# A change to a kernel

A Trainium2 kernel in raw Bass. Each change is traced through the code before it is run; then its result is given, and at the end why.

## The inputs

From the reference program:

~~~python
kernel_name = 'mk_early_fusion_embed_d1_tok_img1024_r4_b71e93'
~~~

The reference program's inputs, by name, type and shape:

~~~text
x: float32 [64, 3, 64, 64]
x_txt: int32 [64, 128]
L0_tok_W: float32 [256, 768]
L0_txt_emb0: float32 [5000, 256]
L0_txt_emb1: float32 [5000, 64]
L0_txt_emb2: float32 [40000, 16]
L0_txt_emb3: float32 [217735, 4]
L0_txt_W0: float32 [256, 256]
L0_txt_W1: float32 [256, 64]
L0_txt_W2: float32 [256, 16]
L0_txt_W3: float32 [256, 4]
L0_attn_W_in: float32 [256, 256]
L0_attn_W_router: float32 [4, 256]
L0_attn_W_kv: float32 [256, 256]
L0_attn_W_beta: float32 [128, 256]
L0_attn_b_beta: float32 [4, 32]
L0_attn_W_q: float32 [32, 256]
L0_attn_W_out: float32 [256, 32]
L0_ffn_gate_w: float32 [8, 256]
L0_ffn_down_w: float32 [8, 64, 256]
L0_ffn_down_b: float32 [8, 64]
L0_ffn_up_w: float32 [8, 256, 64]
L0_ffn_up_b: float32 [8, 256]
~~~

## The kernel

This version passes the check below. Parts that the changes do not touch are left out, as marked.

~~~python
from contextlib import ExitStack
import concourse.bass as bass
from concourse import mybir
P = 128
ALU = mybir.AluOpType
ACT = mybir.ActivationFunctionType
AX = mybir.AxisListType
F32 = mybir.dt.float32
I32 = mybir.dt.int32
U32 = mybir.dt.uint32
ds = bass.ds
EPS_LN = 1e-5
PRIMED = 1
def early_fusion_kernel(nc, patches, wtok, idx, embs, wtxt, w_in, w_proj, b_beta, w_out,
                        gate_w, w_down, w_up, up_b, iota8, out):
    IG, _, FK, GT = patches.shape
    TXT_TILES = idx.shape[1]
    B, T, D = out.shape
    DK = D // P
    NS = w_out.shape[1 - 1] // 4
    NP = w_proj.shape[2]
    TG = GT // B
    NT = GT // P
    NG = T // TG
    TG_TXT = TXT_TILES // NT
    TILES = NG * NT
    HB = 2 * NS
    OPW = 3 * HB + NS
    QO, LO = 6 * HB, 6 * HB + NS
    E = up_b.shape[0]
    C = w_down.shape[3]
    ROWS = [e.shape[0] for e in embs]
    WID = [e.shape[1] for e in embs]
    COL = [sum(WID[:i]) for i in range(5)]
    XW = COL[4]
# ... lines 36 to 42 stand in the diff
        def sb(ctx, name, shape, dt=F32):
            return ctx.enter_context(nc.sbuf_tensor(name, shape, dt))
        def sem(name):
            return whole.enter_context(nc.semaphore(name))
        ps = whole.enter_context(nc.psum_tensor("ps", [P, 8, 512], F32))
        H = sb(whole, "H", [P, TILES, D])
        scal = sb(whole, "scal", [P, T, 8])
        primed = {name: sem(name) for name in (
            "h_ps", "xnT_ps", "xcatT_ready", "p2_ps", "opb_ready", "p1_ps",
            "xpT_ready", "kss_ready", "p2_read_act", "p2_read_dve", "sq_ps", "sqq_ready",
            "state_ready", "xt_ps", "xt_read", "sum_ready",
            "opb_stored0", "opb_stored1")}
        with nc.Block() as block:
            @block.sync
            def _(sp):
                for s in primed.values():
                    sp.sem_inc(s, PRIMED)
        turns_dve, turns_pool = sem("turns_dve"), sem("turns_pool")
        ident = sb(whole, "ident", [P, P])
        fold = sb(whole, "fold", [P, B])
        sel = sb(whole, "sel", [P, 2, P])
        eps_t = sb(whole, "eps_t", [P, 1])
        with ExitStack() as ctx:
            patch_sb = sb(ctx, "patch_sb", [P, IG, FK, GT])
            wtok_sb = sb(ctx, "wtok_sb", [P, FK, D])
            wtxt_sb = sb(ctx, "wtxt_sb", [P, 3, D])
            win_sb = sb(ctx, "win_sb", [P, DK, D])
            wproj_sb = sb(ctx, "wproj_sb", [P, DK, NP])
            bb_sb = sb(ctx, "bb_sb", [P, 2, HB])
# ... lines 72 to 86 left out
            beta_in = sb(ctx, "beta_in", [P, NT, 2, HB])
            ksq = sb(ctx, "ksq", [P, NT, 2, HB])
            opb = sb(ctx, "opb", [P, 2, NT, 2, OPW])
# ... lines 90 to 102 left out
            weights_in, idx_in, patch_in = sem("weights_in"), sem("idx_in"), sem("patch_in")
            masks_step, masks_ready = sem("masks_step"), sem("masks_ready")
            idx_step, rel_ready = sem("idx_step"), sem("rel_ready")
            patch_h = sem("patch_h")
            xcat_clear, rel_staged = sem("xcat_clear"), sem("rel_staged")
            gathered = [sem(f"gathered{u}") for u in range(2)]
            xcatT_ps, xcatT_ready = sem("xcatT_ps"), primed["xcatT_ready"]
            h_ps, h_ready = primed["h_ps"], sem("h_ready")
            stats_ready, mv_ready, std_ready, rstd_ready = (sem("stats_ready"), sem("mv_ready"),
                                                            sem("std_ready"), sem("rstd_ready"))
            xn_ready, xnT_ps, xnT_ready = sem("xn_ready"), primed["xnT_ps"], sem("xnT_ready")
            p1_ps, sg_ready, xpT_ready = primed["p1_ps"], sem("sg_ready"), primed["xpT_ready"]
            p2_ps, p2_read_act, p2_read_dve = primed["p2_ps"], primed["p2_read_act"], primed["p2_read_dve"]
            ksq_ready, kss_ready, beta_in_ready = sem("ksq_ready"), primed["kss_ready"], sem("beta_in_ready")
            opb_ready = primed["opb_ready"]
            opb_stored = [primed[f"opb_stored{u}"] for u in range(2)]
            with nc.Block() as block:
                @block.sync
                def _(sp):
# ... lines 122 to 130 left out
                    def store(n, u):
                        sp.wait_ge(opb_ready, n + 1 + PRIMED)
                        for tp in range(2):
                            dst = opnd[ds(n * TG, TG)].rearrange("(j tp) h b f -> tp b j h f", tp=2)[tp]
                            for j in range(NT):
                                sp.dma_start(dst[:, j], opb[64 * tp:64 * tp + 64, u, j]).then_inc(opb_stored[u], 16)
                    with sp.Fori(0, NG // 2) as i:
                        for u in range(2):
                            store(i * 2 + u, u)
                    for u in range(2):
                        sp.wait_ge(opb_stored[u], 16 * 2 * NT * (NG // 2) + PRIMED)
                @block.gpsimd
                def _(pool):
                    nc.gpsimd.memset(ident[:], 0.0).then_inc(masks_step, 1)
# ... lines 145 to 148 left out
                    nc.gpsimd.affine_select(out=ident[:], in_=ident[:], compare_op=ALU.not_equal, fill=1.0,
# ... lines 150 to 159 left out
                    def gather(n, u, reused):
                        if reused:
                            pool.wait_ge(h_ps, n - 1 + PRIMED)
                            pool.sem_inc(turns_pool, 1)
                        nc.gpsimd.memset(xcat[:, u], 0.0).then_inc(xcat_clear, 1)
                        nc.gpsimd.tensor_copy(rel_g[:, u], rel[:, :, ds(n * NT, NT)]).then_inc(rel_staged, 1)
# ... lines 166 to 177 left out
                    with pool.Fori(1, TG_TXT // 2) as i:
# ... lines 179 to 181 left out
                def _(dve):
# ... lines 183 to 185 left out
                    for t in range(4):
                        nc.vector.tensor_scalar(below[:], idx_f[:], float(LOW[t]), float(1 << 22),
                                                ALU.is_lt, ALU.mult).then_inc(idx_step, 1)
                        dve.wait_ge(idx_step, 2 + t)
                        nc.vector.scalar_tensor_tensor(rel[:, t, :], idx_f[:], float(LOW[t]), below[:],
                                                       ALU.subtract, ALU.add).then_inc(rel_ready, 1)
                        dve.wait_ge(rel_ready, t + 1)
                    def norm_stats(n):
# ... lines 194 to 196 left out
                        for j in range(NT):
                            nc.vector.bn_stats(stats[:, j, :], H[:, ds(n * NT + j, 1), :].rearrange(
# ... lines 199 to 204 left out
                    def norm_apply(n):
# ... lines 206 to 208 left out
                        dve.wait_ge(xnT_ps, n + PRIMED)
                        for j in range(NT):
                            ins = nc.vector.tensor_scalar(
                                xn[:, j, :], H[:, ds(n * NT + j, 1), :].rearrange("p o d -> p (o d)"),
                                mv[:, j, 0:1], rstd[:, j:j + 1], ALU.subtract, ALU.mult)
                        ins.then_inc(xn_ready, 1)
                    def text_evacuate(n, j):
                        dve.wait_ge(xcatT_ps, n * NT + j + 1)
                        dve.wait_ge(h_ps, n + PRIMED)
# ... lines 218 to 221 left out
                    def group(n, text, last):
                        if not last:
# ... lines 224 to 228 left out
                        dve.wait_ge(p2_ps, n + PRIMED)
                        nc.vector.tensor_tensor(xpT[:], P1_PS, sg[:], ALU.mult).then_inc(xpT_ready, 1)
# ... lines 231 to 233 left out
                        dve.wait_ge(p2_read_act, n + 1 + PRIMED)
                        dve.wait_ge(opb_ready, n + PRIMED)
                        for h in range(2):
                            c0 = (3 * h + 2) * HB
                            nc.vector.tensor_tensor(
                                beta_in[:, :, h, :], P2_PS[:, :, c0:c0 + HB],
                                bb_sb[:, h, :].unsqueeze(1).to_broadcast([P, NT, HB]),
                                ALU.add).then_inc(beta_in_ready, 1)
# ... lines 242 to 244 left out
                        nc.vector.tensor_reduce(
                            kss[:, ds(n * NT, NT), :].rearrange("p j n -> p (j n)"),
                            ksq[:].rearrange("p j h (n i) -> p (j h n) i", n=2), AX.X,
                            ALU.add).then_inc(kss_ready, 1)
# ... lines 249 to 252 left out
                    with dve.Fori(0, TG_TXT) as n:
# ... lines 254 to 257 left out
                def _(act):
# ... lines 259 to 267 left out
                    def group(n, u, text, last):
                        act.wait_ge(xnT_ps, n + 1 + PRIMED)
                        act.wait_ge(p1_ps, n + PRIMED)
                        nc.scalar.activation(xnT[:], XNT_PS, ACT.Copy).then_inc(xnT_ready, 1)
                        if not last:
                            norm_std(n + 1)
                        act.wait_ge(p1_ps, n + 1 + PRIMED)
                        act.wait_ge(xpT_ready, n + PRIMED)
                        nc.scalar.activation(sg[:], P1_PS, ACT.Sigmoid).then_inc(sg_ready, 1)
                        act.wait_ge(p2_ps, n + 1 + PRIMED)
                        act.wait_ge(kss_ready, n + PRIMED)
                        for h in range(2):
                            nc.scalar.activation(ksq[:, :, h, :], P2_PS[:, :, 3 * h * HB:3 * h * HB + HB],
                                                 ACT.Square).then_inc(ksq_ready, 1)
                        act.wait_ge(opb_stored[u], (n - u) * (16 * NT) + PRIMED)
                        for h in range(2):
                            nc.scalar.activation(opb[:, u, :, h, 0:2 * HB],
                                                 P2_PS[:, :, 3 * h * HB:3 * h * HB + 2 * HB], ACT.Copy)
                        for h in range(2):
                            ins = nc.scalar.activation(opb[:, u, :, h, 3 * HB:OPW], P2_PS[:, :, QO:QO + NS], ACT.Copy)
                        ins.then_inc(p2_read_act, 1)
                        act.wait_ge(beta_in_ready, 2 * n + 2)
                        nc.scalar.activation(
                            opb[:, u, :, :, 2 * HB:3 * HB].rearrange("p j h f -> p (j h) f"),
                            beta_in[:].rearrange("p j h f -> p (j h) f"), ACT.Sigmoid).then_inc(opb_ready, 1)
                        if text:
                            act.wait_ge(h_ps, n + 1 + PRIMED)
                            nc.scalar.activation(H[:, ds((n + IG) * NT, NT), :], H_PS, ACT.Copy).then_inc(h_ready, 1)
                    act.wait_ge(masks_ready, 5)
                    norm_std(0)
                    with act.Fori(0, TG_TXT // 2) as i:
# ... lines 299 to 303 left out
                def _(pe):
                    pe.wait_ge(patch_in, 16 * (IG + 1))
                    for g in range(IG):
                        for j in range(NT):
                            for k in range(FK):
                                mm = nc.tensor.matmul(ps[:, 2 * g + j // 2, (j % 2) * D:(j % 2) * D + D],
                                                      patch_sb[:, g, k, j * P:(j + 1) * P], wtok_sb[:, k, :],
                                                      start=(k == 0), stop=(k == FK - 1))
                        mm.then_inc(patch_h, 1)
# ... lines 313 to 315 left out
                    def text_transpose(n, j, u):
                        pe.wait_ge(xcatT_ready, n * NT + max(j - 1, 0) + PRIMED)
                        for k, (c0, w) in enumerate(XK):
                            mm = nc.tensor.transpose(ps[0:w, 2 + j % 2, k * P:(k + 1) * P],
                                                     xcat[:, u, j, c0:c0 + w], ident[:])
                        mm.then_inc(xcatT_ps, 1)
                    def text_product(n, j):
                        pe.wait_ge(xcatT_ready, n * NT + j + 1 + PRIMED)
                        for k, (c0, w) in enumerate(XK):
                            mm = nc.tensor.matmul(ps[:, j // 2, (j % 2) * D:(j % 2) * D + D],
                                                  xcatT[0:w, j, k, :], wtxt_sb[0:w, k, :],
                                                  start=(k == 0), stop=(k == len(XK) - 1))
                        return mm
                    def group(n, u, text):
                        pe.wait_ge(xn_ready, n + 1)
                        pe.wait_ge(p2_read_act, n + PRIMED)
                        pe.wait_ge(p2_read_dve, n + PRIMED)
                        for j in range(NT):
                            for k in range(DK):
                                mm = nc.tensor.transpose(ps[:, 4 + k, j * P:(j + 1) * P],
                                                         xn[:, j, k * P:(k + 1) * P], ident[:])
                        mm.then_inc(xnT_ps, 1)
# ... lines 338 to 342 left out
                        for m in range(DK):
                            for k in range(DK):
                                mm = nc.tensor.matmul(ps[:, 6 + m, :], win_sb[:, k, m * P:(m + 1) * P],
                                                      xnT[:, k, :], start=(k == 0), stop=(k == DK - 1))
                        mm.then_inc(p1_ps, 1)
# ... lines 348 to 353 left out
                        pe.wait_ge(xpT_ready, n + 1 + PRIMED)
                        for j in range(NT):
                            for k in range(DK):
                                mm = nc.tensor.matmul(ps[:, 4 + j, 0:NP], xpT[:, k, j * P:(j + 1) * P],
                                                      wproj_sb[:, k, :], start=(k == 0), stop=(k == DK - 1))
                        mm.then_inc(p2_ps, 1)
# ... lines 360 to 362 left out
                    with pe.Fori(0, TG_TXT // 2) as i:
# ... lines 364 to 367 left out
            router_step, wide_ready, wide_moved = sem("router_step"), sem("wide_ready"), sem("wide_moved")
            logits_centred, exp_ready, knorm_ready = sem("logits_centred"), sem("exp_ready"), sem("knorm_ready")
            CT = TILES // 3
            with nc.Block() as block:
# ... lines 372 to 377 left out
                def _(dve):
# ... lines 379 to 383 left out
                    def per_tile(a):
                        return a.unsqueeze(2).to_broadcast([P, TILES, 4])
# ... lines 386 to 389 left out
                    link(nc.vector.tensor_reduce(mx[:], router_lg[:], AX.X, ALU.max))
# ... lines 391 to 393 left out
                    for m in range(4):
                        for n in range(m + 1, 4):
                            link(nc.vector.tensor_tensor(cmp[:], router_lg[:, :, m], router_lg[:, :, n], ALU.is_ge))
                            link(nc.vector.tensor_tensor(rank[:, :, n], rank[:, :, n], cmp[:], ALU.add))
                            link(nc.vector.scalar_tensor_tensor(rank[:, :, m], rank[:, :, m], 1.0, cmp[:],
                                                                ALU.add, ALU.subtract))
                    link(nc.vector.tensor_scalar(rank[:], rank[:], 2.0, None, ALU.is_lt))
                    dve.wait_ge(exp_ready, 1)
                    link(nc.vector.tensor_reduce(tot[:], ex[:], AX.X, ALU.add))
                    link(nc.vector.reciprocal(tot[:], tot[:]))
                    link(nc.vector.tensor_tensor(ex[:], ex[:], per_tile(tot[:]), ALU.mult))
                    link(nc.vector.tensor_copy(halves(4), pairs(ex)))
                    link(nc.vector.tensor_tensor(ex[:], ex[:], rank[:], ALU.mult))
                    link(nc.vector.tensor_reduce(tot[:], ex[:], AX.X, ALU.add))
                    link(nc.vector.tensor_scalar(tot[:], tot[:], 1e-8, None, ALU.add))
                    link(nc.vector.reciprocal(tot[:], tot[:]))
                    link(nc.vector.tensor_tensor(ex[:], ex[:], per_tile(tot[:]), ALU.mult))
                    link(nc.vector.tensor_copy(halves(0), pairs(ex)))
                    link(nc.vector.tensor_scalar(halves(2), pairs(ex), -1.0, 1.0, ALU.mult, ALU.add))
                    dve.wait_ge(knorm_ready, 1)
                    link(nc.vector.tensor_scalar(knorm[:], knorm[:], 1e-6, None, ALU.add))
                    link(nc.vector.reciprocal(knorm[:], knorm[:]))
                    nc.vector.tensor_copy(halves(6), pairs(knorm)).then_inc(wide_ready, 1)
                    dve.wait_ge(wide_moved, 1)
                    for tp in range(2):
                        for c in range(3):
                            for h in range(2):
                                src = ps[64 * h:64 * h + 64, 3 * tp + c, 0:16 * CT].rearrange(
                                    "p (t h f) -> p t h f", h=2, f=8)[:, :, h, :]
                                dst = scal[64 * h:64 * h + 64, :, :].rearrange("p (t tp) f -> p t tp f", tp=2)[
                                    :, c * CT:(c + 1) * CT, tp, :]
                                nc.vector.tensor_copy(dst, src)
                @block.tensor
                def _(pe):
                    pe.wait_ge(wide_ready, 1)
                    for tp in range(2):
                        for c in range(3):
                            mm = nc.tensor.matmul(ps[:, 3 * tp + c, 0:16 * CT], sel[:, tp, :],
                                                  wide[:, c * CT:(c + 1) * CT].rearrange("p t h f -> p (t h f)"),
                                                  start=True, stop=True)
                    mm.then_inc(wide_moved, 1)
        after = whole.enter_context(ExitStack())
        sq = sb(after, "sq", [P, T + 2, HB])
        with ExitStack() as ctx:
            S = sb(ctx, "S", [P, 2, 2, HS])
            sk = sb(ctx, "sk", [P, 2, HS])
            outer = sb(ctx, "outer", [P, 2, HS])
            bS = sb(ctx, "bS", [P, 2, HS])
            upd = sb(ctx, "upd", [P, 2, HS])
            keep = sb(ctx, "keep", [P, 2, HS])
# ... lines 444 to 455 stand in the diff
            def mat(a):
                return a.rearrange("p (i j) -> p i j", j=NS)
            def along_i(a):
                return a.unsqueeze(1).to_broadcast([P, NS, NS])
            def along_j(a):
                return a.unsqueeze(2).to_broadcast([P, NS, NS])
            def step_scalar(t, c):
                return scal[:, ds(t, 1), c:c + 1].rearrange("p o f -> p (o f)")
            with nc.Block() as block:
                @block.sync
                def _(sp):
                    def load(t, s):
                        sp.dma_start(op[:, s, :], opnd[ds(t, 1)].rearrange("o h b f -> (o h b) f")).then_inc(op_in[s], 16)
                    for t in range(3):
                        load(t, t)
                    with sp.Fori(0, T // 4 - 1) as i:
                        for u in range(4):
                            sp.wait_ge(sqq_ready, i * 8 + (2 * u + 2) + PRIMED)
                            load(i * 4 + (u + 3), (u + 3) % 4)
                    sp.wait_ge(sqq_ready, 2 * (T - 4) + 2 + PRIMED)
# ... lines 476 to 508 stand in the diff
                        for u in range(2):
                            t = i * 2 + u
                            for m in range(2):
# ... lines 512 to 586 stand in the diff
            z = sb(ctx, "z", [P, TG, HB])
            zsum = sb(ctx, "zsum", [P, TG, NS])
            zT = sb(ctx, "zT", [P, 2, B])
            stats = sb(ctx, "stats_m", [P, NT, 6])
            mv = sb(ctx, "mv_m", [P, NT, 2])
            std = sb(ctx, "std_m", [P, NT])
            rstd = sb(ctx, "rstd_m", [P, NT])
            xn = sb(ctx, "xn_m", [P, NT, D])
            wout_in, sig_ready, z_step, zsum_ready = sem("wout_in"), sem("sig_ready"), sem("z_step"), sem("zsum_ready")
            zT_ps, zT_ready, y_ps, h2_ready = sem("zT_ps"), sem("zT_ready"), sem("y_ps"), sem("h2_ready")
            stats2, mv2, std2, rstd2, xn2 = sem("stats2"), sem("mv2"), sem("std2"), sem("rstd2"), sem("xn2")
            xt_ps, xt_read = primed["xt_ps"], primed["xt_read"]
            with nc.Block() as block:
                @block.sync
                def _(sp):
                    sp.dma_start(wout_sb[:], w_out).then_inc(wout_in, 16)
                @block.scalar
                def _(act):
                    def gate(g):
                        act.wait_ge(zsum_ready, g)
                        nc.scalar.activation(z[:], sq[:, ds(g * TG + 2, TG), :], ACT.Sigmoid).then_inc(sig_ready, 1)
                    def fold_out(g):
                        act.wait_ge(zT_ps, g + 1)
                        act.wait_ge(y_ps, g)
                        nc.scalar.activation(zT[:], ps[:, 0, 0:2 * B].rearrange("p (c b) -> p c b", c=2),
                                             ACT.Copy).then_inc(zT_ready, 1)
                    def finish(g):
                        act.wait_ge(mv2, g + 1)
                        nc.scalar.activation(std[:], mv[:, :, 1], ACT.Sqrt, bias=eps_t[:]).then_inc(std2, 1)
                        act.wait_ge(xt_ps, g + 1 + PRIMED)
                        for k in range(DK):
                            nc.scalar.activation(XT[:, k, :, ds(g * TG, TG)].rearrange("p b t -> p t b"),
# ... lines 619 to 622 left out
                    with act.Fori(1, NG) as g:
# ... lines 624 to 628 left out
                def _(dve):
                    def block_out(g):
                        s = sq[:, ds(g * TG + 2, TG), :]
                        dve.wait_ge(sig_ready, g + 1)
                        nc.vector.tensor_tensor(z[:], z[:], s, ALU.mult).then_inc(z_step, 1)
                        dve.wait_ge(z_step, g * 3 + 1)
                        nc.vector.tensor_tensor(z[:], z[:], s, ALU.mult).then_inc(z_step, 1)
                        dve.wait_ge(z_step, g * 3 + 2)
                        z4 = z[:].rearrange("p t (n i) -> p t n i", n=2)
                        nc.vector.tensor_tensor(z4, z4, scal[:, ds(g * TG, TG), 4:6].unsqueeze(3).to_broadcast(
                            [P, TG, 2, NS]), ALU.mult).then_inc(z_step, 1)
                        dve.wait_ge(z_step, g * 3 + 3)
                        dve.wait_ge(zT_ps, g)
                        nc.vector.tensor_tensor(zsum[:], z[:, :, 0:NS], z[:, :, NS:HB], ALU.add).then_inc(zsum_ready, 1)
                    def finish(g):
                        hg = H[:, ds(g * NT, NT), :].rearrange("p (q k) d -> p q k d", k=2)
                        dve.wait_ge(y_ps, g + 1)
                        nc.vector.tensor_tensor(hg, hg, ps[:, 2:4, :].rearrange("p k (q d) -> p q k d", d=D),
                                                ALU.add).then_inc(h2_ready, 1)
                        dve.wait_ge(h2_ready, g + 1)
                        dve.sem_inc(turns_dve, 1)
                        for j in range(NT):
                            ins = nc.vector.bn_stats(stats[:, j, :], H[:, ds(g * NT + j, 1), :].rearrange(
# ... lines 652 to 662 left out
                        dve.wait_ge(xt_ps, g + PRIMED)
                        for j in range(NT):
                            ins = nc.vector.tensor_scalar(
                                xn[:, j, :], H[:, ds(g * NT + j, 1), :].rearrange("p o d -> p (o d)"),
                                mv[:, j, 0:1], rstd[:, j:j + 1], ALU.subtract, ALU.mult)
                        ins.then_inc(xn2, 1)
                    block_out(0)
                    with dve.Fori(1, NG) as g:
# ... lines 671 to 674 left out
                def _(pe):
                    def mix(g):
                        pe.wait_ge(zsum_ready, g + 1)
                        pe.wait_ge(zT_ready, g)
                        for c in range(2):
                            mm = nc.tensor.matmul(ps[:, 0, c * B:(c + 1) * B],
                                                  zsum[:, 4 * c:4 * c + 4, :].rearrange("p t i -> p (t i)"),
                                                  fold[:], start=True, stop=True)
                        mm.then_inc(zT_ps, 1)
                        pe.wait_ge(zT_ready, g + 1)
                        pe.wait_ge(h2_ready, g)
                        for t in range(TG):
                            r, j, tp = t % 4, t // 2, t % 2
                            mm = nc.tensor.matmul(
                                ps[B * tp:B * tp + B, 2 + j % 2, (j // 2) * D:(j // 2) * D + D],
                                zT[NS * r:NS * r + NS, t // 4, :], wout_sb[NS * r:NS * r + NS, :],
                                start=True, stop=True)
                        mm.then_inc(y_ps, 1)
                    def turn(g):
                        pe.wait_ge(xn2, g + 1)
                        pe.wait_ge(xt_read, g * DK + PRIMED)
                        for j in range(NT):
                            for k in range(DK):
                                mm = nc.tensor.transpose(ps[:, 4 + k, j * P:(j + 1) * P],
                                                         xn[:, j, k * P:(k + 1) * P], ident[:])
                        mm.then_inc(xt_ps, 1)
                    pe.wait_ge(wout_in, 16)
                    mix(0)
                    with pe.Fori(1, NG) as g:
# ... lines 704 to 706 left out
        with ExitStack() as ctx:
            spare = sq[:].rearrange("p t f -> p (t f)")
# ... lines 709 to 739 left out
            gate_in, pooled_ready, glog_ps, gate_step = (sem("gate_in"), sem("pooled_ready"), sem("glog_ps"),
                                                         sem("gate_step"))
            nmax_ready, gate_exp, topx_ready, topi_out, idx_row_in = (sem("nmax_ready"), sem("gate_exp"),
                                                                     sem("topx_ready"), sem("topi_out"),
                                                                     sem("idx_row_in"))
            dense_ready, dense_ps, denseT_ready, cols_ps = (sem("dense_ready"), sem("dense_ps"),
                                                            sem("denseT_ready"), sem("cols_ps"))
            with nc.Block() as block:
                @block.sync
                def _(sp):
                    for dst, src in ((wd_sb, w_down), (wu_sb, w_up), (upb_sb[:], up_b), (gw_sb[:], gate_w), (iota_sb[:], iota8)):
                        sp.dma_start(dst, src).then_inc(gate_in, 16)
# ... lines 752 to 754 left out
                    sp.dma_start(idx_row[:], topi.rearrange("b k -> (b k)").unsqueeze(0)).then_inc(idx_row_in, 16)
# ... lines 756 to 762 left out
                def _(pe):
                    pe.wait_ge(gate_in, 16 * 5)
                    pe.wait_ge(pooled_ready, 1)
                    for k in range(DK):
                        mm = nc.tensor.matmul(ps[0:B, 0, 0:E], pooled[:, k, :], gw_sb[:, k, :],
                                              start=(k == 0), stop=(k == DK - 1))
                    mm.then_inc(glog_ps, 1)
                    pe.wait_ge(dense_ready, 1)
                    nc.tensor.transpose(ps[0:E, 1, 0:B], dense[:, 0, :], ident[0:B, 0:B]).then_inc(dense_ps, 1)
                    nc.tensor.matmul(ps[:, 2, 0:B], tw_rep[:].rearrange("p k c -> p (k c)"), ident[0:B, 0:B],
                                     start=True, stop=True)
                    pe.wait_ge(denseT_ready, 1)
                    for k in range(DK):
                        mm = nc.tensor.matmul(ps[:, 3, k * B:(k + 1) * B], upb_sb[:, k * P:(k + 1) * P],
                                              denseT[:], start=True, stop=True)
                    mm.then_inc(cols_ps, 1)
                @block.vector
                def _(dve):
# ... lines 781 to 785 left out
                    nc.vector.tensor_reduce(pooled[:].rearrange("p k b -> p (k b)"),
                                            XT[:].rearrange("p k b t -> p (k b) t"), AX.X,
                                            ALU.add).then_inc(pooled_ready, 1)
# ... lines 789 to 792 left out
                    nc.vector.tensor_scalar(nmax[:], top8[:, 0:1], -1.0, None, ALU.mult).then_inc(nmax_ready, 1)
# ... lines 794 to 807 left out
                    nc.vector.tensor_tensor(dense[:, 0, :], dense[:, 0, :], dense[:, 1, :],
                                            ALU.add).then_inc(dense_ready, 1)
# ... lines 810 to 819 left out
            wd_ready, wu_ready, down_ps, gelu_ready = sem("wd_ready"), sem("wu_ready"), sem("down_ps"), sem("gelu_ready")
            scaled_ready, up_ps, out_read_act, out_read_dve = (sem("scaled_ready"), sem("up_ps"),
                                                               sem("out_read_act"), sem("out_read_dve"))
# ... lines 823 to 834 left out
            with nc.Block() as block:
                @block.gpsimd
                def _(pool):
# ... lines 838 to 846 left out
                    def step(b, u, first, last):
                        if not last:
                            stage(b + 1, 1 - u, b)
# ... lines 850 to 852 left out
                def _(dve):
                    def stage(b, s, before):
# ... lines 855 to 857 left out
                        for k, e in enumerate(chosen):
                            nc.vector.tensor_copy(
                                wd_st[:, s, :, k, :],
                                wd_sb[:, ds(e, 1), :, :].rearrange("p o k c -> p (o k) c")).then_inc(wd_ready, 1)
                    def evacuate(b, s):
                        dve.wait_ge(up_ps, b + 1)
                        nc.vector.tensor_scalar(
                            XT[:, 1, ds(b, 1), :].rearrange("p o t -> p (o t)"), ps[:, 4 + 2 * s + 1, 0:T],
                            column(ubT[:, 1], b), None, ALU.add).then_inc(out_read_dve, 1)
                    def step(b, u, first, last):
                        if not last:
                            stage(b + 1, 1 - u, b)
                        dve.wait_ge(gelu_ready, b + 1)
                        nc.vector.tensor_scalar(act_s[:, u, :], act_g[:, u, :], column(twcol, b), None,
                                                ALU.mult).then_inc(scaled_ready, 1)
                        if not first:
                            evacuate(b - 1, 1 - u)
# ... lines 875 to 878 left out
                def _(act):
# ... lines 880 to 884 left out
                    def step(b, u, first, last):
                        act.wait_ge(wu_ready, b * 2 + 2)
                        act.wait_ge(down_ps, b + 1)
                        act.wait_ge(scaled_ready, b)
                        nc.scalar.activation(act_g[:, u, :], ps[:, u, 0:T], ACT.Gelu,
                                             bias=wu_st[:, u, D:D + 1]).then_inc(gelu_ready, 1)
                        if not first:
                            evacuate(b - 1, 1 - u)
# ... lines 893 to 895 left out
                def _(pe):
                    def down(b, s):
                        pe.wait_ge(wd_ready, b * 2 + 2)
                        for k in range(DK):
                            mm = nc.tensor.matmul(ps[:, s, 0:T], wd_st[:, s, k].rearrange("p e c -> p (e c)"),
                                                  XT[:, k, ds(b, 1), :].rearrange("p o t -> p (o t)"),
                                                  start=(k == 0), stop=(k == DK - 1))
                        mm.then_inc(down_ps, 1)
                    def step(b, u, first, last):
                        if not last:
                            pe.wait_ge(gelu_ready, b)
                            down(b + 1, 1 - u)
                        pe.wait_ge(scaled_ready, b + 1)
                        pe.wait_ge(wu_ready, b * 2 + 2)
                        if not first:
                            pe.wait_ge(out_read_act, b - 1)
                            pe.wait_ge(out_read_dve, b - 1)
                        for k in range(DK):
                            mm = nc.tensor.matmul(ps[:, 4 + 2 * u + k, 0:T], wu_st[:, u, k * P:(k + 1) * P],
                                                  act_s[:, u, :], start=True, stop=True)
                        mm.then_inc(up_ps, 1)
                    down(0, 0)
                    peeled(pe, step)
        staged_act, staged_dve, out_ps, sum_ready, stored = (sem("staged_act"), sem("staged_dve"), sem("out_ps"),
                                                             primed["sum_ready"], sem("stored"))
        with nc.Block() as block:
# ... lines 922 to 926 left out
            def _(act):
                def stage(g, u):
                    act.wait_ge(sum_ready, g + PRIMED)
# ... lines 930 to 935 left out
            def _(pe):
                with pe.Fori(0, NG // 2) as i:
                    for u in range(2):
                        g = i * 2 + u
                        pe.wait_ge(staged_act, g * 2 + 2)
                        for j in range(NT):
                            for k in range(DK):
                                mm = nc.tensor.transpose(
                                    ps[:, 2 * u + j // 2, (j % 2) * D + k * P:(j % 2) * D + (k + 1) * P],
                                    stg[:, u, k, j * P:(j + 1) * P], ident[:])
                        mm.then_inc(out_ps, 1)
            @block.vector
            def _(dve):
                with dve.Fori(0, NG // 2) as i:
                    for u in range(2):
# ... lines 951 to 953 left out
                        nc.vector.tensor_tensor(
                            hg, hg, ps[:, 2 * u:2 * u + 2, :].rearrange("p k (j d) -> p (k j) d", d=D),
                            ALU.add).then_inc(sum_ready, 1)
            @block.sync
            def _(sp):
                with sp.Fori(0, NG) as g:
                    sp.wait_ge(sum_ready, g + 1 + PRIMED)
                    for tp in range(2):
                        sp.dma_start(
                            out[:, ds(g * TG, TG), :].rearrange("b (j tp) d -> tp b j d", tp=2)[tp],
                            H[B * tp:B * tp + B, ds(g * NT, NT), :]).then_inc(stored, 16)
                sp.wait_ge(stored, 16 * 2 * NG)
def kernel(x, x_txt, L0_tok_W, L0_txt_emb0, L0_txt_emb1, L0_txt_emb2, L0_txt_emb3, L0_txt_W0, L0_txt_W1,
# ... lines 967 to 973 left out
    B, CI, IM, _ = x.shape
    PA = 16
    G = IM // PA
    D = L0_tok_W.shape[0]
    T = G * G + x_txt.shape[1]
    NB, NS = L0_attn_b_beta.shape
    E, C, _ = L0_ffn_down_w.shape
# ... lines 981 to 1019 left out
~~~

## The check

Each version is built for the chip and then run in the instruction-level simulator with its race detector on. The run must end, and the outputs must be finite and agree with the reference within bounds. A version can fail by a data race, a semaphore race, a deadlock, NaN or inf, wrong values, a read of memory that it has not written, or a refusal by the build. The simulator fills memory that was never written with NaN and refuses most reads of bytes that still belong to an earlier tile.

## Change 1, to the kernel above

~~~diff
--- before.py
+++ after.py
@@ -36,7 +36,8 @@
     LOW = [sum(ROWS[:i]) for i in range(4)]
     XK = [(0, P), (P, P), (2 * P, XW - 2 * P)]
     HS = NS * NS
-    JQ = 8
+    JQ = 4
+    SPLIT = HS // 2
     opnd = nc.dram_tensor("operands_dram", [T, 2, B, OPW], F32).ap()
     topi = nc.dram_tensor("top_index_dram", [B, 2], U32).ap()
     with ExitStack() as whole:
@@ -444,12 +445,11 @@
             sqq = sb(ctx, "sqq", [P, 2, HS])
             op = sb(ctx, "op", [P, 4, OPW])
             kn = sb(ctx, "kn", [P, 2, HB])
-            nret = sb(ctx, "nret", [P, 2, NS])
             delta = sb(ctx, "delta", [P, 2, NS])
+            minus_ident = sb(ctx, "minus_ident", [P, P])
             op_in = [sem(f"op_in{s}") for s in range(4)]
             junk_ready, kn_ready, state_ready = sem("junk_ready"), sem("kn_ready"), primed["state_ready"]
-            sk_ready, ret_ps, nret_ready, delta_ready = (sem("sk_ready"), sem("ret_ps"), sem("nret_ready"),
-                                                         sem("delta_ready"))
+            sk_ready, ret_ps, delta_ready, arg_ps = sem("sk_ready"), sem("ret_ps"), sem("delta_ready"), sem("arg_ps")
             outer_ready, bS_ready, arg_ready = sem("outer_ready"), sem("bS_ready"), sem("arg_ready")
             upd_ready, keep_ready = sem("upd_ready"), sem("keep_ready")
             sqq_ready, sq_ps, sq_ready = primed["sqq_ready"], primed["sq_ps"], sem("sq_ready")
@@ -476,33 +476,41 @@
                     load(T - 1, 3)
                 @block.gpsimd
                 def _(pool):
-                    def q_product(t, u, q_slot):
+                    def unit_key(t, u, loads):
+                        pool.wait_ge(op_in[u], loads)
+                        nc.gpsimd.tensor_tensor(
+                            kn[:, u % 2].rearrange("p (n j) -> p n j", n=2),
+                            op[:, u, 0:HB].rearrange("p (n j) -> p n j", n=2),
+                            scal[:, ds(t, 1), 6:8].rearrange("p o f -> p (o f)").unsqueeze(2).to_broadcast(
+                                [P, 2, NS]), ALU.mult).then_inc(kn_ready, 1)
+                    def decay_product(t, u, m):
+                        pool.wait_ge(state_ready, t * 2 + (m + 1) + PRIMED)
+                        nc.gpsimd.tensor_tensor(
+                            mat(bS[:, m]), mat(S[:, u % 2, m]),
+                            along_j(op[:, u, 2 * HB + m * NS:2 * HB + (m + 1) * NS]),
+                            ALU.mult).then_inc(bS_ready, 1)
+                    def q_product(t, u, q_slot, m):
+                        pool.wait_ge(state_ready, t * 2 + (m + 1) + PRIMED)
+                        pool.wait_ge(sq_ps, t * 2 + PRIMED)
+                        nc.gpsimd.tensor_tensor(mat(sqq[:, m]), mat(S[:, u % 2, m]),
+                                                along_i(op[:, q_slot, 3 * HB:OPW]),
+                                                ALU.mult).then_inc(sqq_ready, 1)
+                    def step(t, u, loads, last):
                         for m in range(2):
-                            pool.wait_ge(state_ready, t * 2 + (m + 1) + PRIMED)
-                            pool.wait_ge(sq_ps, t * 2 + PRIMED)
-                            nc.gpsimd.tensor_tensor(mat(sqq[:, m]), mat(S[:, u % 2, m]),
-                                                    along_i(op[:, q_slot, 3 * HB:OPW]),
-                                                    ALU.mult).then_inc(sqq_ready, 1)
+                            decay_product(t, u, m)
+                            q_product(t, u, (u + 3) % 4, m)
+                        if not last:
+                            unit_key(t + 1, (u + 1) % 4, loads + (16 if u == 3 else 0))
                     nc.gpsimd.memset(op[:, 3], 0.0).then_inc(junk_ready, 1)
                     pool.wait_ge(junk_ready, 1)
-                    with pool.Fori(0, T // 4) as i:
+                    unit_key(0, 0, 16)
+                    with pool.Fori(0, T // 4 - 1) as i:
                         for u in range(4):
-                            t = i * 4 + u
-                            pool.wait_ge(op_in[u], i * 16 + 16)
-                            pool.wait_ge(state_ready, t * 2 + PRIMED)
-                            nc.gpsimd.tensor_tensor(
-                                kn[:, u % 2].rearrange("p (n j) -> p n j", n=2),
-                                op[:, u, 0:HB].rearrange("p (n j) -> p n j", n=2),
-                                scal[:, ds(t, 1), 6:8].rearrange("p o f -> p (o f)").unsqueeze(2).to_broadcast(
-                                    [P, 2, NS]), ALU.mult).then_inc(kn_ready, 1)
-                            for m in range(2):
-                                pool.wait_ge(state_ready, t * 2 + (m + 1) + PRIMED)
-                                nc.gpsimd.tensor_tensor(
-                                    mat(bS[:, m]), mat(S[:, u % 2, m]),
-                                    along_j(op[:, u, 2 * HB + m * NS:2 * HB + (m + 1) * NS]),
-                                    ALU.mult).then_inc(bS_ready, 1)
-                            q_product(t, u, (u + 3) % 4)
-                    q_product(T, T, 3)
+                            step(i * 4 + u, u, i * 16 + 16, False)
+                    for u in range(4):
+                        step(T - 4 + u, u, 16 * (T // 4), u == 3)
+                    for m in range(2):
+                        q_product(T, T, 3, m)
                 @block.scalar
                 def _(act):
                     with act.Fori(0, T // 2) as i:
@@ -512,75 +520,117 @@
                                 act.wait_ge(state_ready, t * 2 + (m + 1) + PRIMED)
                                 nc.scalar.activation(keep[:, m], S[:, u, m], ACT.Copy,
                                                      scale=step_scalar(t, 2 + m)).then_inc(keep_ready, 1)
-                            for m in range(2):
-                                act.wait_ge(arg_ready, t * 2 + (m + 1))
-                                nc.scalar.activation(upd[:, m], outer[:, m], ACT.Tanh).then_inc(upd_ready, 1)
+                            act.wait_ge(arg_ready, t * 2 + 1)
+                            nc.scalar.activation(upd[:, 0], outer[:, 0], ACT.Tanh).then_inc(upd_ready, 1)
+                            act.wait_ge(arg_ready, t * 2 + 2)
+                            nc.scalar.activation(upd[:, 1, 0:SPLIT], outer[:, 1, 0:SPLIT],
+                                                 ACT.Tanh).then_inc(upd_ready, 1)
+                            act.wait_ge(arg_ps, t + 1)
+                            nc.scalar.activation(upd[:, 1, SPLIT:HS], ps[:, 4, 0:HS - SPLIT],
+                                                 ACT.Tanh).then_inc(upd_ready, 1)
                 @block.tensor
                 def _(pe):
-                    def row_sums(dst, src):
+                    def row_sums(dst, weights, src, value=None):
                         for c in range(NS // JQ):
-                            mm = nc.tensor.matmul(dst, ident[:], mat(src)[:, :, c * JQ:(c + 1) * JQ],
+                            mm = nc.tensor.matmul(dst, weights[:], mat(src)[:, :, c * JQ:(c + 1) * JQ],
                                                   start=(c == 0), stop=(c == NS // JQ - 1))
+                            if value is not None and c == 0:
+                                nc.tensor.matmul(dst.rearrange("p (i j) -> p i j", j=JQ)[:, :, 0], ident[:],
+                                                 value, start=False, stop=False)
                         return mm
-                    def q_sums(t):
-                        for m in range(2):
-                            pe.wait_ge(sqq_ready, t * 2 + (m + 1) + PRIMED)
-                            pe.wait_ge(sq_ready, t * 2 + (m + 1))
-                            row_sums(ps[:, 2 + m, 0:NS * JQ], sqq[:, m]).then_inc(sq_ps, 1)
-                    with pe.Fori(0, T) as t:
-                        for m in range(2):
-                            pe.wait_ge(sk_ready, t * 2 + (m + 1))
-                            row_sums(ps[:, m, 0:NS * JQ], sk[:, m]).then_inc(ret_ps, 1)
-                        q_sums(t)
-                    q_sums(T)
+                    def residual(t, u, m):
+                        pe.wait_ge(sk_ready, t * 2 + (m + 1))
+                        row_sums(ps[:, m, 0:NS * JQ], minus_ident, sk[:, m],
+                                 op[:, u, HB + m * NS:HB + (m + 1) * NS]).then_inc(ret_ps, 1)
+                    def q_sums(t, m):
+                        pe.wait_ge(sqq_ready, t * 2 + (m + 1) + PRIMED)
+                        if m == 1:
+                            pe.wait_ge(sq_ready, t * 2 + 1)
+                        row_sums(ps[:, 2 + m, 0:NS * JQ], ident, sqq[:, m]).then_inc(sq_ps, 1)
+                    with pe.Fori(0, T // 4) as i:
+                        for u in range(4):
+                            t = i * 4 + u
+                            residual(t, u, 0)
+                            q_sums(t, 0)
+                            residual(t, u, 1)
+                            pe.wait_ge(bS_ready, t * 2 + 2)
+                            nc.tensor.matmul(ps[:, 4, 0:HS - SPLIT], ident[:], bS[:, 1, SPLIT:HS],
+                                             start=True, stop=False)
+                            pe.wait_ge(outer_ready, t * 3 + 3)
+                            nc.tensor.matmul(ps[:, 4, 0:HS - SPLIT], ident[:], outer[:, 1, SPLIT:HS],
+                                             start=False, stop=True).then_inc(arg_ps, 1)
+                            q_sums(t, 1)
+                    q_sums(T, 0)
+                    q_sums(T, 1)
                 @block.vector
                 def _(dve):
                     def partial(b):
                         return ps[:, b, 0:NS * JQ].rearrange("p (i j) -> p i j", j=JQ)
-                    def q_reduce(t):
-                        dve.wait_ge(sq_ps, t * 2 + PRIMED)
-                        for m in range(2):
-                            nc.vector.tensor_reduce(
-                                sq[:, ds(t, 1), m * NS:(m + 1) * NS].rearrange("p o f -> p (o f)"),
-                                partial(2 + m), AX.X, ALU.add).then_inc(sq_ready, 1)
+                    def q_reduce(slot, m, sums):
+                        dve.wait_ge(sq_ps, sums + PRIMED)
+                        nc.vector.tensor_reduce(
+                            sq[:, ds(slot, 1), m * NS:(m + 1) * NS].rearrange("p o f -> p (o f)"),
+                            partial(2 + m), AX.X, ALU.add).then_inc(sq_ready, 1)
+                    def key_product(t, u, m):
+                        dve.wait_ge(state_ready, t * 2 + (m + 1) + PRIMED)
+                        nc.vector.tensor_tensor(mat(sk[:, m]), mat(S[:, u % 2, m]),
+                                                along_i(kn[:, u % 2, m * NS:(m + 1) * NS]),
+                                                ALU.mult).then_inc(sk_ready, 1)
+                    def residual(t, m):
+                        dve.wait_ge(ret_ps, t * 2 + (m + 1))
+                        nc.vector.tensor_reduce(delta[:, m], partial(m), AX.X, ALU.add).then_inc(delta_ready, 1)
+                    def outer_product(u, m, i0, i1):
+                        nc.vector.tensor_tensor(
+                            mat(outer[:, m])[:, i0:i1, :],
+                            delta[:, m, i0:i1].unsqueeze(2).to_broadcast([P, i1 - i0, NS]),
+                            kn[:, u % 2, m * NS:(m + 1) * NS].unsqueeze(1).to_broadcast([P, i1 - i0, NS]),
+                            ALU.mult).then_inc(outer_ready, 1)
+                    def new_state(t, u, m):
+                        dve.wait_ge(keep_ready, t * 2 + (m + 1))
+                        dve.wait_ge(upd_ready, t * 3 + 2 * m + 1)
+                        nc.vector.scalar_tensor_tensor(
+                            S[:, (u + 1) % 2, m], upd[:, m], step_scalar(t, m), keep[:, m],
+                            ALU.mult, ALU.add).then_inc(state_ready, 1)
+                    def step(t, u, last):
+                        residual(t, 0)
+                        q_reduce(t, 1, t * 2)
+                        dve.wait_ge(delta_ready, t * 2 + 1)
+                        outer_product(u, 0, 0, NS)
+                        dve.wait_ge(outer_ready, t * 3 + 1)
+                        dve.wait_ge(bS_ready, t * 2 + 1)
+                        nc.vector.tensor_tensor(outer[:, 0], outer[:, 0], bS[:, 0], ALU.add).then_inc(arg_ready, 1)
+                        residual(t, 1)
+                        dve.wait_ge(delta_ready, t * 2 + 2)
+                        outer_product(u, 1, 0, SPLIT // NS)
+                        outer_product(u, 1, SPLIT // NS, NS)
+                        dve.wait_ge(outer_ready, t * 3 + 2)
+                        dve.wait_ge(bS_ready, t * 2 + 2)
+                        nc.vector.tensor_tensor(outer[:, 1, 0:SPLIT], outer[:, 1, 0:SPLIT], bS[:, 1, 0:SPLIT],
+                                                ALU.add).then_inc(arg_ready, 1)
+                        dve.wait_ge(sqq_ready, t * 2 + PRIMED)
+                        new_state(t, u, 0)
+                        q_reduce(t + 1, 0, t * 2 + 1)
+                        if not last:
+                            dve.wait_ge(kn_ready, t + 2)
+                            key_product(t + 1, u + 1, 0)
+                        new_state(t, u, 1)
+                        if not last:
+                            key_product(t + 1, u + 1, 1)
+                    nc.vector.tensor_scalar(minus_ident[:], ident[:], -1.0, None, ALU.mult)
                     for m in range(2):
                         nc.vector.memset(ps[:, 2 + m, 0:NS * JQ], 0.0)
                         nc.vector.memset(S[:, 0, m], 0.0).then_inc(state_ready, 1)
-                    with dve.Fori(0, T // 4) as i:
+                    dve.wait_ge(kn_ready, 1)
+                    for m in range(2):
+                        key_product(0, 0, m)
+                    with dve.Fori(0, T // 4 - 1) as i:
                         for u in range(4):
-                            t = i * 4 + u
-                            dve.wait_ge(kn_ready, t + 1)
-                            for m in range(2):
-                                dve.wait_ge(state_ready, t * 2 + (m + 1) + PRIMED)
-                                nc.vector.tensor_tensor(mat(sk[:, m]), mat(S[:, u % 2, m]),
-                                                        along_i(kn[:, u % 2, m * NS:(m + 1) * NS]),
-                                                        ALU.mult).then_inc(sk_ready, 1)
-                            q_reduce(t)
-                            for m in range(2):
-                                dve.wait_ge(ret_ps, t * 2 + (m + 1))
-                                nc.vector.tensor_reduce(nret[:, m], partial(m), AX.X, ALU.add,
-                                                        negate=True).then_inc(nret_ready, 1)
-                                dve.wait_ge(nret_ready, t * 2 + (m + 1))
-                                nc.vector.tensor_tensor(delta[:, m], nret[:, m],
-                                                        op[:, u, HB + m * NS:HB + (m + 1) * NS],
-                                                        ALU.add).then_inc(delta_ready, 1)
-                                dve.wait_ge(delta_ready, t * 2 + (m + 1))
-                                nc.vector.tensor_tensor(mat(outer[:, m]), along_j(delta[:, m]),
-                                                        along_i(kn[:, u % 2, m * NS:(m + 1) * NS]),
-                                                        ALU.mult).then_inc(outer_ready, 1)
-                                dve.wait_ge(outer_ready, t * 2 + (m + 1))
-                                dve.wait_ge(bS_ready, t * 2 + (m + 1))
-                                nc.vector.tensor_tensor(outer[:, m], outer[:, m], bS[:, m],
-                                                        ALU.add).then_inc(arg_ready, 1)
-                            dve.wait_ge(sqq_ready, t * 2 + PRIMED)
-                            for m in range(2):
-                                dve.wait_ge(keep_ready, t * 2 + (m + 1))
-                                dve.wait_ge(upd_ready, t * 2 + (m + 1))
-                                nc.vector.scalar_tensor_tensor(
-                                    S[:, (u + 1) % 2, m], upd[:, m], step_scalar(t, m), keep[:, m],
-                                    ALU.mult, ALU.add).then_inc(state_ready, 1)
-                    q_reduce(T)
-                    q_reduce(T + 1)
+                            step(i * 4 + u, u, False)
+                    for u in range(4):
+                        step(T - 4 + u, u, u == 3)
+                    q_reduce(T, 1, 2 * T)
+                    q_reduce(T + 1, 0, 2 * T + 1)
+                    q_reduce(T + 1, 1, 2 * T + 2)
         XT = sb(after, "XT", [P, DK, B, T])
         with ExitStack() as ctx:
             wout_sb = sb(ctx, "wout_sb", [P, D])
~~~

### Trace

1. Hunks in diff order.
   - `JQ = 4`, `SPLIT = HS // 2`.
   - `nret` and `nret_ready` go; `minus_ident` and `arg_ps` come.
   - Pool: `unit_key` moves one step ahead; `decay_product` and `q_product` interleave per `m`; the last four steps are peeled.
   - ACT: three tanh pieces per step, the third from PSUM bank 4.
   - PE: residual by `minus_ident` plus a value matmul (banks 0, 1); bank 4 sums `bS` and `outer`; `q_sums` splits per `m` (banks 2, 3), and its `sq_ready` wait stays only for `m == 1`.
   - DVE: `step` reordered; `q_reduce` takes slot, `m` and sum count.

2. Shapes. `zT[NS * r:...]` with r up to 3 gives NS = 32, so HS = 1024 and SPLIT = 512. Bank 4 takes 512 fp32, exactly 2 KiB. `row_sums` issues 8 matmuls of 32×4 = 128 columns. The value matmul writes 32 columns at step 4, `start=False`, after c = 0 set the bits on all 128; it therefore adds. The reduction over 4 gives value minus the retrieved sum, the old `delta`. `minus_ident` adds 512 B per partition where `nret` freed 256 B, and the semaphore count is unchanged.

3. Who fills `minus_ident`? The first DVE instruction. PE first reads it after `sk_ready` >= 1, incremented by a later DVE instruction on a queue that the Trainium skill calls strict FIFO. The `op` value that PE reads is covered by `sk_ready`, whose `key_product` follows `kn_ready`, whose `unit_key` waited on `op_in[u]`.

4. `op` reuse: load t+3 overwrites slot (t-1)%4 after `sqq_ready` 2t+2 (+1). The second `q_product(t)` waits for `sq_ps` 2t, which PE gives in `q_sums(t-1, 1)`, after both value matmuls of t-1. The new PE reader is ordered before the load.

5. `unit_key` counts: trip i, u = 3 asks slot 0 for i*16+32, the next load. In the peeled tail `loads` is 16*(T//4), and u = 3 skips the key. `kn[(t+1)%2]` was last read by DVE at t-1; Pool first passed `state_ready` 2t+2 (+1), which is `new_state(t-1, 1)`, after those reads.

6. Bank 4. PE at t waits for `bS_ready` 2t+2 and `outer_ready` 3t+3; DVE increments `outer_ready` three times a step, so 3t+3 is the second half. ACT reads after `arg_ps` t+1. Does the next `start=True` run over ACT's read? It needs `bS_ready` 2t+4, hence `state_ready` 2t+4 (+1), hence `new_state(t, 1)`, which waits for `upd_ready` 3t+3, the tanh from PSUM. The same chain protects `bS[:, 1]` and `outer[:, 1]`.

7. `upd_ready`: 3t+1 for m = 0 and 3t+3 for m = 1 by `t * 3 + 2 * m + 1`; both match ACT's order. `new_state(t, 0)` overwrites the buffer holding S of t-1; `sqq_ready` 2t (+1) covers `q_product(t-1)`, and the keep and bS waits cover the other readers.

8. Deadlock? At t = 0, DVE gives sk 1 and 2, PE gives `ret_ps` 1, and Pool gives `sqq_ready` 1 (+1) with `sq_ps` primed. PE then runs `q_sums(0, 0)` and residual 1. DVE's `q_reduce(0, 1, 0)` passes at once and gives `sq_ready` 1 for `q_sums(0, 1)`. `key_product(1)` needs `kn_ready` 2, given after `q_product(0, 1)`, which needs only state 2. No cycle appears, and the tail does not add one: `q_product(T, 0)` needs `sq_ps` 2T, which `q_sums(T-1, 1)` gives.

9. Slots: the sums of t go to slot t+1 for both halves. Slot 0's first half is no longer written, but the printed gate and block readers start at `g * TG + 2`. The uses of `spare` are left out and not judged.

10. Bank 3. `q_sums(t, 1)` overwrites what `q_reduce(t, 1)` reads. DVE's increments run 2t+1 for `q_reduce(t, 1)` and 2t+2 for `q_reduce(t+1, 0)`; PE's `sq_ready` wait of 2t+1 is exactly that read. At T, 2T+1 is given by `q_reduce(T, 1, 2 * T)` after the loop.

11. Bank 2. `q_sums(t, 0)` has lost `sq_ready`. Its victim is the read in `q_reduce(t, 0)`, issued in DVE step t-1. What replaces the wait? For t < T, PE first passes `residual(t, u, 0)` on `sk_ready` 2t+1. DVE issues `key_product(t, 0)` after `q_reduce(t, 0)` in step t-1, so FIFO order carries the read. At t = 0 the earlier access is the memset, also before `key_product(0, 0, 0)`. The loop is closed.

12. The epilogue `q_sums(T, 0)` has no residual before it, and step T-1 with `last` true issues no `key_product`. Its one wait is `sqq_ready` 2T+1 (+1), from Pool's `q_product(T, T, 3, 0)`. That waits for `state_ready` 2T+1 (+1) and `sq_ps` 2T (+1). With two initial memsets, `state_ready` 2T+1 is `new_state(T-1, 0)`.

13. DVE's order in step T-1 is `new_state(t, 0)`, then `q_reduce(t + 1, 0, t * 2 + 1)`, then `new_state(t, 1)`. So the increment reaching PE through Pool comes before the bank 2 read, `q_reduce(T, 0)`, rather than after it.

14. Does another PE wait include that read? The previous PE waits in trip T-1 are `sk_ready` 2T, `bS_ready` 2T, `outer_ready` 3T, `sqq_ready` 2T (+1) and `sq_ready` 2T-1. `sk_ready` 2T comes from step T-2; `outer_ready` 3T precedes `new_state(T-1, 0)`; `sq_ready` 2T-1 is `q_reduce(T-1, 1)`. The needed value is `sq_ready` 2T. Only `q_sums(T, 1)` asks for more, 2T+1, and it follows the write.

15. PE's write of `ps[:, 2, 0:128]` and DVE's read of those bytes are thus unordered. In time the 1024-element Pool product probably leaves the short reduction ahead, so values likely survive; but that is duration, not a semaphore. The Trainium skill asks for PSUM accesses by two engines to be guarded per bank and quadrant.

16. Forecast: operands, counts and values appear sound, and no deadlock appears. The one fault met is the missing order on bank 2 at the final `q_sums(T, 0)`, which a detector that follows semaphore order should report as a data race. The remaining doubt is whether the detector judges by actual overlap alone.

Verdict before the run: it fails with a data race (chance of passing: 22 in 100).

### Result

The version failed with a data race.

~~~text
PsumBankConflict: PSUM bank conflict (core 0): PE WRITE(ps) and the earlier DVE READ(ps) both use PSUM bank 2, partitions 0-31, and nothing orders them: the earlier instruction is DVE instruction #2385 and engine PE is only synchronized with DVE instructions through #2384.
Prior Instruction I-2208 : DVE TensorReduce wait:S[sq_ps]>=288 out=[dt.float32@sq_set+9216:[[9344, 128], [1, 32]]] in=[dt.float32@ps_set+1024:[[4096, 128], [4, 32], [1, 4]]] op=AluOpType.add axis=AxisListType.X  update:S[sq_ready]++1
Current Instruction I-1754 :  PE Matmult wait:S[sqq_ready]>=290 out=[dt.float32@ps_set+1024:[[4096, 128], [1, 128]]] in=[dt.float32@sqq_set:[[2048, 128], [32, 32], [1, 4]], dt.float32@ident_set:[[128, 128], [1, 128]]] start_tensor_calc=True stop_tensor_calc=False tile_size=(128, 128) tile_position=(0, 0) 
~~~

## Trying a fix

Step 14 found it: the epilogue `q_sums(T, 0)` lacks `sq_ready` 2T. With T = 144, PE's `sqq_ready` 290 meets the bank 2 read that waits for `sq_ps` 288, DVE #2385, while PE has reached #2384. A repair can supply that wait once, where no residual precedes.

~~~diff
--- before.py
+++ after.py
@@ -561,4 +561,5 @@
                                              start=False, stop=True).then_inc(arg_ps, 1)
                             q_sums(t, 1)
+                    pe.wait_ge(sq_ready, 2 * T)
                     q_sums(T, 0)
                     q_sums(T, 1)
~~~

`sq_ready` reaches 2T = 288 exactly at `q_reduce(T, 0)`, so the final bank 2 write now follows its read. That read needs only `sq_ps` 2T-1 (+1), already given by `q_sums(T-1, 0)`, so no cycle arises. The next increment, from `q_reduce(T, 1)`, follows the counted ones in DVE's order. What remains is a fault after this point that the race hid: values, or a left-out reader of `sq` slot 0. Chance of passing: 90 in 100.

The patched version passed the check.

The pass confirms that the one missing order was the final bank 2 write against its read. The added wait cures the fault: it orders exactly that pair and keeps the whole change, giving up only an epilogue overlap that was the race. The wait could also stand in `q_sums`, as `sq_ready` `t * 2 + m` for both halves; that form was not run, nor was the patched version run on a chip.

## Why change 1 failed

The deciding rule is in the message and in the Trainium skill's PSUM page: two engines on one bank and quadrant must be ordered, since the hardware does not arbitrate. Before the change, `q_sums` waited on `sq_ready` for both halves, in the epilogue too. Overlap on a chip would raise an error and can spoil the read; the long Pool product probably keeps them apart, but this was not run.

The trace in hindsight. Steps 12 to 14 decided it, and their counts hold for T = 144. Step 15's timing remark is an estimate. The result settles step 16's doubt as far as it goes: the detector reported a missing order. Since the patched version, with only the added wait, passed, the deadlock and value checks of steps 2 to 10 are supported in the simulator.

To carry over. When a software-pipelined loop drops a wait because another semaphore implies it, recheck the peeled last step and the epilogue: list what each remaining wait reaches there, and compare it with the other engines' last accesses to the PSUM bank or buffer about to be overwritten.
